# Main-phase reschedule: residual input double-buffered and updated in place, Toeplitz side table added to h per conv bank, and the second transpose moved to another PSUM pair

A Trainium2 kernel in raw Bass, reviewed for correctness before it was run.

## The reference

~~~python
import numpy as np
import jax
import jax.numpy as jnp
def _softmax(x, axis=-1):
    return jax.nn.softmax(x, axis=axis)
def _gelu(x):
    return jax.nn.gelu(x, approximate=True)
def _silu(x):
    return jax.nn.silu(x)
def _sigmoid(x):
    return jax.nn.sigmoid(x)
def _layernorm(x, axis=-1, eps=1e-05):
    m = jnp.mean(x, axis=axis, keepdims=True)
    v = jnp.var(x, axis=axis, keepdims=True)
    return (x - m) / jnp.sqrt(v + eps)
def _scatter_add(tgt, idx, src, axis=0):
    return tgt.at[idx].add(src)
def _segment_sum(src, seg, n):
    return jax.ops.segment_sum(src, seg, n)
kernel_name = 'mk_adaln_d1_jaxref_r4_92e646'
def setup_inputs(seed: int=0):
    np.random.seed(seed)
    _w = jnp.asarray
    def _L0_attn_setup():
        import jax, jax.numpy as jnp
        import numpy as np
        LN_EPS = 1e-05
        def _layernorm(x, w, b):
            mu = jnp.mean(x, axis=-1, keepdims=True)
            var = jnp.mean(jnp.square(x - mu), axis=-1, keepdims=True)
            return (x - mu) * jax.lax.rsqrt(var + LN_EPS) * w + b
        def _s4d(u, log_tau, log_dt, mix, D):
            B, C, T = u.shape
            tau = jax.nn.softplus(log_tau)
            dt = jax.nn.softplus(log_dt)
            t = jnp.arange(T, dtype=jnp.float32)
            E = jnp.exp(-(tau * dt)[:, None] * t[None, :])
            E = jax.lax.stop_gradient(E)
            K = mix @ E
            n = 2 * T
            Uf = jnp.fft.rfft(u, n=n, axis=-1)
            Kf = jnp.fft.rfft(K, n=n, axis=-1)
            y = jnp.fft.irfft(Uf * Kf[None], n=n, axis=-1)[..., :T]
            return y + D[None, :, None] * u
        key = jax.random.key(seed)
        ks = jax.random.split(key, 8)
        B, T, C, N = (4, 1024, 256, 64)
        H = 4 * C
        x = jax.random.normal(ks[0], (B, T, C), dtype=jnp.float32)
        log_tau = jnp.zeros((N,), dtype=jnp.float32)
        log_dt = jnp.zeros((), dtype=jnp.float32)
        mix = jax.random.normal(ks[1], (C, N), dtype=jnp.float32) * 0.02
        D = jnp.ones((C,), dtype=jnp.float32)
        norm1_w = jnp.ones((C,), dtype=jnp.float32)
        norm1_b = jnp.zeros((C,), dtype=jnp.float32)
        norm2_w = jnp.ones((C,), dtype=jnp.float32)
        norm2_b = jnp.zeros((C,), dtype=jnp.float32)
        fc1_w = jax.random.normal(ks[2], (H, C), dtype=jnp.float32) * 0.02
        fc1_b = jnp.zeros((H,), dtype=jnp.float32)
        fc2_w = jax.random.normal(ks[3], (C, H), dtype=jnp.float32) * 0.02
        fc2_b = jnp.zeros((C,), dtype=jnp.float32)
        return {'x': x, 'log_tau': log_tau, 'log_dt': log_dt, 'mix': mix, 'D': D, 'norm1_w': norm1_w, 'norm1_b': norm1_b, 'norm2_w': norm2_w, 'norm2_b': norm2_b, 'fc1_w': fc1_w, 'fc1_b': fc1_b, 'fc2_w': fc2_w, 'fc2_b': fc2_b}
    _L0_attn_in = _L0_attn_setup()
    def _L0_ffn_setup():
        import jax, jax.numpy as jnp
        import numpy as np
        D_MODEL = 256
        key = jax.random.key(seed)
        k_x, k_w, k_a1, k_a2 = jax.random.split(key, 4)
        x = jax.random.normal(k_x, (4, 512, D_MODEL), dtype=jnp.float32)
        weight = jax.random.normal(k_w, (D_MODEL, D_MODEL), dtype=jnp.float32) * 0.02
        aux_weight1 = jax.random.normal(k_a1, (D_MODEL, D_MODEL), dtype=jnp.float32) * 0.02
        aux_weight2 = jax.random.normal(k_a2, (D_MODEL, D_MODEL), dtype=jnp.float32) * 0.02
        bias = jnp.zeros((D_MODEL,), dtype=jnp.float32)
        return {'x': x, 'weight': weight, 'aux_weight1': aux_weight1, 'aux_weight2': aux_weight2, 'bias': bias}
    _L0_ffn_in = _L0_ffn_setup()
    _L0_c = _w((lambda *s: np.random.randn(*s).astype(np.float32) * 0.05)(4, 256))
    _L0_wmod = _w((lambda *s: np.random.randn(*s).astype(np.float32) * 0.05)(256, 6 * 256) * 256 ** (-0.5))
    _d = {'L0_attn_x': _L0_attn_in['x'], 'L0_attn_log_tau': _L0_attn_in['log_tau'], 'L0_attn_log_dt': _L0_attn_in['log_dt'], 'L0_attn_mix': _L0_attn_in['mix'], 'L0_attn_D': _L0_attn_in['D'], 'L0_attn_norm1_w': _L0_attn_in['norm1_w'], 'L0_attn_norm1_b': _L0_attn_in['norm1_b'], 'L0_attn_norm2_w': _L0_attn_in['norm2_w'], 'L0_attn_norm2_b': _L0_attn_in['norm2_b'], 'L0_attn_fc1_w': _L0_attn_in['fc1_w'], 'L0_attn_fc1_b': _L0_attn_in['fc1_b'], 'L0_attn_fc2_w': _L0_attn_in['fc2_w'], 'L0_attn_fc2_b': _L0_attn_in['fc2_b'], 'L0_ffn_weight': _L0_ffn_in['weight'], 'L0_ffn_aux_weight1': _L0_ffn_in['aux_weight1'], 'L0_ffn_aux_weight2': _L0_ffn_in['aux_weight2'], 'L0_ffn_bias': _L0_ffn_in['bias'], 'L0_c': _L0_c, 'L0_wmod': _L0_wmod}
    _x0 = _d['L0_attn_x']
    _d['L0_attn_x'] = jax.random.normal(jax.random.fold_in(jax.random.key(seed), 1), (4, 2048, 256), dtype=_x0.dtype)
    del _x0
    return _d
def reference(L0_attn_x, L0_attn_log_tau, L0_attn_log_dt, L0_attn_mix, L0_attn_D, L0_attn_norm1_w, L0_attn_norm1_b, L0_attn_norm2_w, L0_attn_norm2_b, L0_attn_fc1_w, L0_attn_fc1_b, L0_attn_fc2_w, L0_attn_fc2_b, L0_ffn_weight, L0_ffn_aux_weight1, L0_ffn_aux_weight2, L0_ffn_bias, L0_c, L0_wmod):
    def _L0_attn_ref(x, log_tau, log_dt, mix, D, norm1_w, norm1_b, norm2_w, norm2_b, fc1_w, fc1_b, fc2_w, fc2_b):
        import jax, jax.numpy as jnp
        import numpy as np
        LN_EPS = 1e-05
        def _layernorm(x, w, b):
            mu = jnp.mean(x, axis=-1, keepdims=True)
            var = jnp.mean(jnp.square(x - mu), axis=-1, keepdims=True)
            return (x - mu) * jax.lax.rsqrt(var + LN_EPS) * w + b
        def _s4d(u, log_tau, log_dt, mix, D):
            B, C, T = u.shape
            tau = jax.nn.softplus(log_tau)
            dt = jax.nn.softplus(log_dt)
            t = jnp.arange(T, dtype=jnp.float32)
            E = jnp.exp(-(tau * dt)[:, None] * t[None, :])
            E = jax.lax.stop_gradient(E)
            K = mix @ E
            n = 2 * T
            Uf = jnp.fft.rfft(u, n=n, axis=-1)
            Kf = jnp.fft.rfft(K, n=n, axis=-1)
            y = jnp.fft.irfft(Uf * Kf[None], n=n, axis=-1)[..., :T]
            return y + D[None, :, None] * u
        h = _layernorm(x, norm1_w, norm1_b)
        h2 = _s4d(jnp.swapaxes(h, 1, 2), log_tau, log_dt, mix, D)
        x = x + jnp.swapaxes(h2, 1, 2)
        g = _layernorm(x, norm2_w, norm2_b)
        g = jax.nn.gelu(g @ fc1_w.T + fc1_b, approximate=False)
        g = g @ fc2_w.T + fc2_b
        return x + g
    def _L0_ffn_ref(x, weight, aux_weight1, aux_weight2, bias):
        import jax, jax.numpy as jnp
        import numpy as np
        D_MODEL = 256
        h = jnp.einsum('btc,cd->btd', x, weight)
        h = jnp.einsum('btc,cd->btd', h, aux_weight1)
        h = jnp.einsum('btc,cd->btd', h, aux_weight2)
        return jnp.tanh(h + bias)
    x = L0_attn_x
    mod = (_silu(L0_c) @ L0_wmod).reshape(L0_c.shape[0], 6, 1, -1)
    sa, ca, ga, sb, cb, gb = (mod[:, 0], mod[:, 1], mod[:, 2], mod[:, 3], mod[:, 4], mod[:, 5])
    ga = (2 * (ga >= 0) - 1) * jnp.maximum(jnp.abs(ga), 0.25)
    gb = (2 * (gb >= 0) - 1) * jnp.maximum(jnp.abs(gb), 0.25)
    h = _layernorm(x, axis=-1) * (1 + ca) + sa
    x = x + ga * _L0_attn_ref(h, L0_attn_log_tau, L0_attn_log_dt, L0_attn_mix, L0_attn_D, L0_attn_norm1_w, L0_attn_norm1_b, L0_attn_norm2_w, L0_attn_norm2_b, L0_attn_fc1_w, L0_attn_fc1_b, L0_attn_fc2_w, L0_attn_fc2_b)
    h = _layernorm(x, axis=-1) * (1 + cb) + sb
    x = x + gb * _L0_ffn_ref(h, L0_ffn_weight, L0_ffn_aux_weight1, L0_ffn_aux_weight2, L0_ffn_bias)
    return x
_drawn_inputs = setup_inputs
def setup_inputs(seed=0):
    import zlib
    import numpy as np
    out = dict(_drawn_inputs(seed))
    spreads = {'L0_attn_log_tau': (0.0, 0.8),
     'L0_attn_D': (1.0, 0.2),
     'L0_attn_norm1_w': (1.0, 0.2),
     'L0_attn_norm1_b': (0.0, 0.311),
     'L0_attn_norm2_w': (1.0, 0.6),
     'L0_attn_norm2_b': (0.0, 2.0),
     'L0_attn_fc1_b': (0.0, 0.8),
     'L0_attn_fc2_b': (0.0, 0.345),
     'L0_ffn_bias': (0.0, 1.97)}
    factors = {'L0_ffn_weight': 7.9, 'L0_ffn_aux_weight1': 7.887, 'L0_ffn_aux_weight2': 7.879}
    for name, (base, spread) in spreads.items():
        noise = np.random.default_rng([zlib.crc32(name.encode()), seed]).standard_normal(out[name].shape)
        drawn = base * np.exp(spread * noise) if base else spread * noise
        out[name] = jnp.asarray(drawn.astype(out[name].dtype))
    for name, factor in factors.items():
        out[name] = (out[name] * factor).astype(out[name].dtype)
    return out
~~~

## The kernel before

This version passed the check below.

Parts that the change does not touch are left out, as marked.

~~~python
from contextlib import ExitStack
import concourse.bass as bass
from concourse import mybir
F32 = mybir.dt.float32
F32R = mybir.dt.float32r
ALU = mybir.AluOpType
ACT = mybir.ActivationFunctionType
P = 128
BANK = 512
EPS = 1e-5
GATE_MIN = 0.25
LOG1P_TERMS = 9
FC2_LAG = 3
HID_RING = 4
SLOT_CHANS = 16
SLOTS = 2
def adaln_block(nc, x, log_tau, log_dt, mix, D, n1w, n1b, n2w, n2b, fc1_w, fc1_b, fc2_w, fc2_b,
                w0, w1, w2, fbias, cond, wmod, out):
    B, T, C = x.shape
    N = mix.shape[1]
    HID = fc1_w.shape[0]
    G = T // P
    KB = C // P
    MB = HID // P
    HALF = P // 2
    TILES = G * B
    NMOD = wmod.shape[1] // C
    MOD_BANKS = NMOD * C // BANK
    SA, CA, GA, SB, CB, GB, GAB2 = range(NMOD + 1)
    BANK_CHANS = BANK // TILES
    CONV_BANKS = C // BANK_CHANS
# ... lines 32 to 34 left out
    with ExitStack() as ctx:
        def tile(stack, name, shape, dt=F32, side="left"):
            return stack.enter_context(nc.sbuf_tensor(name, shape, dt, side=side))
        def sem(name):
            return ctx.enter_context(nc.semaphore(name))
# ... lines 40 to 104 left out
        fc2_hi = tile(ctx, "fc2_hi", [P, MB, C], F32R, side="right")
        fc2_lo = tile(ctx, "fc2_lo", [P, MB, C], F32R, side="right")
        raw = ExitStack()
        w_raw = tile(raw, "w_raw", [P, 2, BANK], side="right")
        raw.close()
        conv.close()
        xr = tile(ctx, "xr", [P, B, C])
        s1 = tile(ctx, "s1", [P, B, C])
        x2 = tile(ctx, "x2", [P, B, C])
        zn = tile(ctx, "zn", [P, B, C])
        zf = tile(ctx, "zf", [P, B, C])
        tb = tile(ctx, "tb", [P, B, C])
        gT = tile(ctx, "gT", [P, KB, BANK])
        g_hi = tile(ctx, "g_hi", [P, KB, BANK], F32R)
        g_lo = tile(ctx, "g_lo", [P, KB, BANK], F32R)
        fT = tile(ctx, "fT", [P, KB, BANK])
        f_hi = tile(ctx, "f_hi", [P, KB, BANK], F32R)
        f_lo = tile(ctx, "f_lo", [P, KB, BANK], F32R)
# ... lines 123 to 125 left out
        ps = ctx.enter_context(nc.psum_tensor("ps", [P, 8, BANK], F32))
        acc, f1, tr, fo = (ps[:, 2 * i:2 * i + 2, :] for i in range(4))
        def by_batch(pair):
            return pair.rearrange("p a n -> p (a n)").rearrange("p (b c) -> p b c", c=C)
        mod_d = nc.dram_tensor("mod_d", (B, NMOD + 1, C), F32, kind="Internal").ap()
        toep_d = nc.dram_tensor("toep_d", (HALF, C, HALF), F32, kind="Internal").ap()
        x_g = x.rearrange("b (g p) c -> g p b c", p=P)
        out_g = out.rearrange("b (g p) c -> g p b c", p=P)
        cond_in, logs_in, wmod_in, mix_in, norm1_in = sem("cond_in"), sem("logs_in"), sem("wmod_in"), sem("mix_in"), sem("norm1_in")
        b2_in, ffn_in, columns_in, mod_out, k_out = sem("b2_in"), sem("ffn_in"), sem("columns_in"), sem("mod_out"), sem("k_out")
        a_in, gates_in, mod_columns_in = sem("a_in"), sem("gates_in"), sem("mod_columns_in")
        x_in = [sem("x_in0"), sem("x_in1")]
        toep_in = [sem(f"toep_in{s}") for s in range(SLOTS)]
        fc_in = [sem("fc_in0"), sem("fc_in1")]
        xr_in, stored = sem("xr_in"), sem("stored")
        tables_set, ident_set = sem("tables_set"), sem("ident_set")
        cond_exp, sil_step, log_exp, sp_step = sem("cond_exp"), sem("sil_step"), sem("log_exp"), sem("sp_step")
        mod_mm, mod_step, mod_rows = sem("mod_mm"), sem("mod_step"), sem("mod_rows")
        decay_done, mix_tr, mix_step, wz_tr, wz_done, dg_done = (sem("decay_done"), sem("mix_tr"), sem("mix_step"),
                                                                 sem("wz_tr"), sem("wz_done"), sem("dg_done"))
        k_mm, k_step, k_ready = sem("k_mm"), sem("k_step"), sem("k_ready")
        f_step, f_ready, p_mm, p_done = sem("f_step"), sem("f_ready"), sem("p_mm"), sem("p_done")
        ffn_tr, ffn_trd, ffn_mm, m12_done, wf_done, wf_split = (sem("ffn_tr"), sem("ffn_trd"), sem("ffn_mm"), sem("m12_done"),
                                                                sem("wf_done"), sem("wf_split"))
        bn_done = [sem("bn_x"), sem("bn_h")]
        parts_done = [sem("parts_x"), sem("parts_h")]
        mv_done = [sem("mv_x"), sem("mv_h")]
        ve_done = [sem("ve_x"), sem("ve_h")]
        rstd_done = [sem("rstd_x"), sem("rstd_h")]
        nmr_done = [sem("nmr_x"), sem("nmr_h")]
        z_done, za_done, h_done, zh_done = sem("z_done"), sem("za_done"), sem("h_done"), sem("zh_done")
        z_mm, st_done, y_mul, y_mm, y_added = sem("z_mm"), sem("st_done"), sem("y_mul"), sem("y_mm"), sem("y_added")
        conv_mm, conv_added = sem("conv_mm"), sem("conv_added")
        wt_tr, wt_hi, wt_lo = sem("wt_tr"), sem("wt_hi"), sem("wt_lo")
        x1_done, zn_done, zn_tr, gT_done, g_split = sem("x1_done"), sem("zn_done"), sem("zn_tr"), sem("gT_done"), sem("g_split")
        fc1_mm, gelu_done, hid_split, fc2_mm = sem("fc1_mm"), sem("gelu_done"), sem("hid_split"), sem("fc2_mm")
        g_hi_done, hid_hi_done, f_hi_done = sem("g_hi_done"), sem("hid_hi_done"), sem("f_hi_done")
        s1_done, s2_done, xg_done, x2_done = sem("s1_done"), sem("s2_done"), sem("xg_done"), sem("x2_done")
        zf_done, zf_tr, fT_done, f_split, f_mm = sem("zf_done"), sem("zf_tr"), sem("fT_done"), sem("f_split"), sem("f_mm")
        fb_done, tanh_done, gated, out_done = sem("fb_done"), sem("tanh_done"), sem("gated"), sem("out_done")
        def live(k):
            return not isinstance(k, int) or 0 <= k < G
        def after(k):
            return not isinstance(k, int) or k >= 0
        def sweep(eng, step, first, last, full_from, full_to):
            for t in range(first, full_from):
# ... lines 172 to 176 left out
                step(t, t % 2)
        STEPS = dict(first=-1, last=G + 1, full_from=2, full_to=G - 3)
        def group(t, k):
            return t[:, k, :, :] if isinstance(k, int) else t[:, bass.ds(k, 1), :, :].rearrange("p o b c -> p (o b) c")
        def dram_group(t, k):
            return t[k, :, :, :] if isinstance(k, int) else t[bass.ds(k, 1), :, :, :].rearrange("o p b c -> (o p) b c")
        def times_of(k):
            v = p_tab[:, k:k + 1, :] if isinstance(k, int) else p_tab[:, bass.ds(k, 1), :]
            return v.to_broadcast([P, B, C])
        def over_batches(t):
            return t.unsqueeze(1).to_broadcast([P, B, C])
        def column(v):
            return v.rearrange("(k p) -> p k", p=P)
        def spread(v, parts):
            return v.unsqueeze(0).to_broadcast([parts, v.shape[0]])
        POOL_TABLES = 14
        N_SP = LOG1P_TERMS + 9
        FC1_BANKS = KB * HID // BANK
        WEIGHT_BANKS = FC1_BANKS + MB * C // BANK
# ... lines 196 to 200 left out
        def _(sp):
            def load_x(k, par):
                sp.dma_start(xa[:, par, :, :], dram_group(x_g, k)).then_inc(x_in[par], 16)
            sp.dma_start(wm[:, :, :], wmod.rearrange("(k p) n -> p k n", p=P)).then_inc(wmod_in, 16)
            load_x(0, 0)
# ... lines 206 to 214 left out
            def rows(q, t, s):
                src = bass.AP(tensor=mod_d.tensor, offset=q * C, ap=[[0, P], [(NMOD + 1) * C, B], [1, C]])
                sp.dma_start(t[:, :, :], src).then_inc(s, 16)
            rows(CA, a_t, a_in)
            rows(SA, sa_t, a_in)
            for q, t in ((GA, ga_t), (GB, gb_t), (GAB2, gab2_t)):
                rows(q, t, gates_in)
            with nc.allow_non_contiguous_dma(reason="a few hundred words, once"):
                for q, t in ((CB, cb_c), (SB, sb_c)):
                    for k in range(KB):
                        src = bass.AP(tensor=mod_d.tensor, offset=q * C + k * P, ap=[[1, P], [(NMOD + 1) * C, B]])
                        sp.dma_start(t[:, k, :], src).then_inc(mod_columns_in, 16)
            sp.wait_ge(k_ready, 1)
            for k in range(KB):
                row = kpad[:, k, :]
                src = bass.AP(tensor=row.tensor, offset=row.offset + HALF - 1, ap=[row.ap[0], [-1, HALF], [1, HALF]])
                sp.dma_start(toep_d[:, k * P:(k + 1) * P, :].rearrange("s c t -> c s t"), src).then_inc(k_out, 16)
            def step_x(k, par):
                sp.wait_ge(h_done, k - 1)
                load_x(k, par)
            def load_toep(slot):
                ring = slot % SLOTS
                for half in range(2):
                    src = toep_d[:, slot * SLOT_CHANS:(slot + 1) * SLOT_CHANS, :]
                    sp.dma_start(toep[half * HALF:(half + 1) * HALF, ring, :, :], src).then_inc(toep_in[ring], 16)
            for k in range(2, 4):
                step_x(k, k % 2)
            sp.wait_ge(k_out, 16 * KB)
            sp.wait_ge(wf_split, 1)
            sp.wait_ge(p_done, G // B)
            for slot in range(SLOTS):
                load_toep(slot)
# ... lines 247 to 250 left out
            for q in range(WEIGHT_BANKS):
# ... lines 252 to 257 left out
                else:
                    m = (q - FC1_BANKS) * 2
                    src = fc2_w.rearrange("(k p) n -> p k n", p=P)[:, :, m * P:(m + 2) * P]
                    dst = w_raw[:, q % 2, :].rearrange("p (k n) -> p k n", k=KB)
                sp.dma_start(dst, src).then_inc(fc_in[q % 2], 16)
            for slot in range(SLOTS, C // SLOT_CHANS):
                sp.wait_ge(conv_mm, (slot - SLOTS + 1) * SLOT_CHANS // BANK_CHANS)
                load_toep(slot)
            def step(i, par):
                if live(i - 2):
                    sp.wait_ge(out_done, i - 1)
                    sp.dma_start(dram_group(out_g, i - 2), tb[:, :, :]).then_inc(stored, 16)
                if live(i):
                    if isinstance(i, int) and i == 0:
                        sp.wait_ge(conv_added, CONV_BANKS)
                    else:
                        sp.wait_ge(x2_done, i)
                    sp.dma_start(xr[:, :, :], dram_group(x_g, i)).then_inc(xr_in, 16)
            sweep(sp, step, **STEPS)
            sp.wait_ge(stored, 16 * G)
        @block.gpsimd
        def _(pool):
            steps = [0]
            def alone(ins):
# ... lines 282 to 303 left out
            assert steps[0] == POOL_TABLES
            def rsqrt(which, n, par):
                pool.wait_ge(ve_done[which], n)
                pool.tensor_tensor(rstd[:, which, par, :], ve[:, which, :], mhalf[:, :], ALU.pow) \
                    .then_inc(rstd_done[which], 1)
            def step(t, par):
# ... lines 310 to 312 left out
                if live(t):
                    rsqrt(1, t + 1, par)
                if live(k):
                    if isinstance(k, int) and k == 0:
                        pool.wait_ge(a_in, 32)
                    pool.wait_ge(z_done, k + 1)
                    pool.tensor_tensor(xa[:, 1 - par, :, :], xa[:, 1 - par, :, :], a_t[:, :, :], ALU.mult).then_inc(za_done, 1)
                    pool.wait_ge(za_done, k + 1)
                    pool.tensor_tensor(group(h, k), xa[:, 1 - par, :, :], sa_t[:, :, :], ALU.add).then_inc(h_done, 1)
            sweep(pool, step, **STEPS)
            def main(i, par):
                if live(i + 1):
                    if isinstance(i, int) and i == -1:
                        pool.wait_ge(conv_added, CONV_BANKS)
                        pool.wait_ge(p_done, G // B)
                        pool.wait_ge(gates_in, 48)
                    pool.tensor_tensor(group(h, i + 1), group(h, i + 1), times_of(i + 1), ALU.add).then_inc(x1_done, 1)
                if live(i - 2):
                    pool.wait_ge(tanh_done, i - 1)
                    pool.tensor_tensor(tb[:, :, :], tb[:, :, :], gb_t[:, :, :], ALU.mult).then_inc(gated, 1)
                if live(i + 1):
                    rsqrt(0, G + i + 2, 1 - par)
                if live(i - 1):
                    pool.wait_ge(s2_done, i)
                    pool.wait_ge(xg_done, i)
                    if after(i - 2):
                        pool.wait_ge(out_done, i - 1)
                    pool.tensor_tensor(x2[:, :, :], s1[:, :, :], xr[:, :, :], ALU.add).then_inc(x2_done, 1)
                    rsqrt(1, G + i, 1 - par)
                if live(i):
                    pool.wait_ge(xr_in, (i + 1) * 16)
                    pool.tensor_tensor(xr[:, :, :], xr[:, :, :], gab2_t[:, :, :], ALU.add).then_inc(xg_done, 1)
            sweep(pool, main, **STEPS)
        @block.scalar
        def _(act):
            with nc.allow_non_contiguous_dma(reason="columns of a few hundred words, once"):
                for k in range(KB):
                    act.dma_start(condT[:, k, :], cond[:, k * P:(k + 1) * P].rearrange("b p -> p b")).then_inc(cond_in, 16)
                act.dma_start(logs[top, 0:1], log_tau.unsqueeze(1)).then_inc(logs_in, 16)
                act.dma_start(logs[bot, 0:1], log_tau.unsqueeze(1)).then_inc(logs_in, 16)
                act.dma_start(logs[:, 1:2], bass.AP(tensor=log_dt.tensor, offset=0, ap=[[0, P], [1, 1]])).then_inc(logs_in, 16)
                for dup in range(2):
                    act.dma_start(mixn[:, :, dup, :], mix.rearrange("(k p) n -> p k n", p=P)).then_inc(mix_in, 16)
# ... lines 356 to 362 left out
            act.wait_ge(cond_in, 16 * KB)
            act.activation(sil[:, 0, :, :], condT[:, :, :], ACT.Exp, scale=-1.0).then_inc(cond_exp, 1)
            act.wait_ge(sp_step, 1)
            act.activation(spl[:, 1, :], spl[:, 0, :], ACT.Exp, scale=-1.0).then_inc(log_exp, 1)
            act.wait_ge(sp_step, N_SP)
            act.wait_ge(tables_set, POOL_TABLES)
# ... lines 369 to 372 left out
            act.activation(e_y[top, :], times[top, 2, :], ACT.Exp, scale=nega[top, 0:1])
            act.activation(e_y[bot, HALF:P], times[bot, 2, HALF:P], ACT.Exp, scale=nega[bot, 0:1]).then_inc(decay_done, 1)
            act.wait_ge(ffn_tr, 1)
            act.copy(wT[:, :, :, :].rearrange("p a k c -> p a (k c)"), fo).then_inc(ffn_trd, 1)
            act.wait_ge(ffn_mm, 1)
            act.copy(m12[:, :, :].rearrange("p k c -> p (k c)"), acc[:, 0, :]).then_inc(m12_done, 1)
            act.wait_ge(ffn_mm, 2)
            act.copy(wf[:, :, :].rearrange("p k c -> p (k c)"), acc[:, 1, :]).then_inc(wf_done, 1)
            for r in range(G // B):
                act.wait_ge(p_mm, r + 1)
                act.copy(p_tab[:, r * B:(r + 1) * B, :], by_batch((f1, fo)[r % 2])).then_inc(p_done, 1)
            def normed(out_of, in_of, which, par, done):
                for b in range(B):
                    last = act.activation(out_of[:, b, :], in_of[:, b, :], ACT.Identity,
                                          bias=nmr[:, which, par, b:b + 1], scale=rstd[:, which, par, b:b + 1])
                last.then_inc(done, 1)
            def step(t, par):
                if live(t - 1):
# ... lines 391 to 395 left out
                if live(t + 1):
                    act.wait_ge(nmr_done[0], t + 2)
                    normed(xa[:, 1 - par, :, :], xa[:, 1 - par, :, :], 0, 1 - par, z_done)
                if live(t):
                    if isinstance(t, int) and t == 0:
# ... lines 401 to 404 left out
                        act.wait_ge(wf_split, 1)
                        act.wait_ge(p_done, G // B)
                    act.wait_ge(nmr_done[1], t + 1)
                    normed(group(zh, t), group(h, t), 1, par, zh_done)
            sweep(act, step, **STEPS)
            act.wait_ge(y_added, G)
            for q, dst in enumerate(weight_banks(fc1_hi, fc2_hi)):
                act.wait_ge(wt_tr, q + 1)
                act.copy(dst, tr[:, q % 2, :]).then_inc(wt_hi, 1)
            act.wait_ge(conv_added, CONV_BANKS)
            def main(i, par):
                def gelu(m):
                    act.wait_ge(fc1_mm, i * MB + m + 1)
                    if m >= 2 or after(i - 1):
                        act.wait_ge(hid_split, i * MB + m - 1)
                    act.activation(gel[:, m % 2, :], f1[:, m % 2, :], ACT.Gelu, bias=fc1b_c[:, m:m + 1]).then_inc(gelu_done, 1)
                if live(i - 2):
                    act.wait_ge(fb_done, i - 1)
                    act.activation(tb[:, :, :], tb[:, :, :], ACT.Tanh).then_inc(tanh_done, 1)
                if live(i):
                    gelu(0)
                    gelu(1)
                if live(i + 1):
                    act.wait_ge(nmr_done[0], G + i + 2)
                    normed(zn, group(h, i + 1), 0, 1 - par, zn_done)
                if live(i):
                    for m in range(2, 5):
                        gelu(m)
                if live(i - 1):
                    act.wait_ge(nmr_done[1], G + i)
                    normed(zf, x2, 1, 1 - par, zf_done)
                if live(i):
                    gelu(5)
                if live(i - 1):
                    act.wait_ge(zf_tr, i)
                    if isinstance(i, int) and i == 1:
                        act.wait_ge(mod_columns_in, 16 * 2 * KB)
                    for k in range(KB):
                        for b in range(B):
                            last = act.activation(fT[:, k, b * P:(b + 1) * P], tr[:, k, b * P:(b + 1) * P], ACT.Identity,
                                                  bias=sb_c[:, k, b:b + 1], scale=cb_c[:, k, b:b + 1])
                    last.then_inc(fT_done, 1)
                if live(i):
                    gelu(6)
                    gelu(7)
                if live(i + 1):
                    act.wait_ge(zn_tr, i + 2)
                    if isinstance(i, int) and i == -1:
                        act.wait_ge(columns_in, 64)
                    for k in range(KB):
                        last = act.activation(gT[:, k, :], tr[:, k, :], ACT.Identity,
                                              bias=n2b_c[:, k:k + 1], scale=n2w_c[:, k:k + 1])
                    last.then_inc(gT_done, 1)
            sweep(act, main, **STEPS)
        @block.vector
        def _(v):
            v.wait_ge(cond_exp, 1)
            v.tensor_scalar(sil[:, 0, :, :], sil[:, 0, :, :], 1.0, None, ALU.add).then_inc(sil_step, 1)
            v.wait_ge(sil_step, 1)
            v.reciprocal(sil[:, 1, :, :], sil[:, 0, :, :]).then_inc(sil_step, 1)
            v.wait_ge(sil_step, 2)
            v.tensor_tensor(sil[:, 0, :, :], sil[:, 1, :, :], condT[:, :, :], ALU.mult).then_inc(sil_step, 1)
            done = [0]
            def chain(ins):
                done[0] += 1
                ins.then_inc(sp_step, 1)
                v.wait_ge(sp_step, done[0])
            absx, y, den, s, s2, q, pos = (spl[:, i, :] for i in range(7))
            v.wait_ge(logs_in, 48)
# ... lines 474 to 503 left out
            v.wait_ge(b2_in, 16)
            v.tensor_tensor(modr[:, GAB2, :], modr[:, GA, :], b2r[:, :], ALU.mult).then_inc(mod_rows, 1)
            v.wait_ge(mix_tr, 1)
            v.wait_ge(norm1_in, 80)
            mixps = f1[:, 1, 0:C]
            v.tensor_tensor(mixw[:, :], mixps, n1w_t[:, :], ALU.mult)
            v.tensor_tensor(mixb[top, :], mixps[top, :], n1b_t[top, :], ALU.mult)
            v.tensor_tensor(mixb[HALF:HALF + 1, :], drow[HALF:HALF + 1, :], n1b_t[HALF:HALF + 1, :], ALU.mult).then_inc(mix_step, 1)
            v.wait_ge(wz_tr, 1)
            v.tensor_copy(w_z[:, :], tr[:, 0, 0:P]).then_inc(wz_done, 1)
            v.wait_ge(decay_done, 1)
            v.wait_ge(ident_set, 1)
            v.tensor_scalar(d_g[:, :], ident[top, :], decay[top, 2, 1:2], None, ALU.mult).then_inc(dg_done, 1)
            v.tensor_tensor(dcol[:, 0, :], dcol[:, 0, :], dcol[:, 1, :], ALU.mult).then_inc(k_step, 1)
            v.wait_ge(k_mm, 1)
            v.tensor_copy(kpad[:, :, HALF - 1:P - 1], tr[:, 1, 0:P].rearrange("p (k d) -> p k d", k=KB)).then_inc(k_step, 1)
            v.wait_ge(k_step, 2)
            v.tensor_tensor(kpad[:, :, HALF - 1], kpad[:, :, HALF - 1], dcol[:, 0, :], ALU.add).then_inc(k_ready, 1)
            v.tensor_tensor_scan(f_first[:, :], ones[top, :], decay[top, 0, :], 0.0, ALU.mult, ALU.add).then_inc(f_step, 1)
            v.wait_ge(f_step, 1)
            v.tensor_scalar(gk[:, 0, 0:G], decay[top, 2, 0:G], f_first[:, P - 1:P], None, ALU.mult).then_inc(f_step, 1)
            v.wait_ge(f_step, 2)
            v.tensor_tensor_scan(gk[:, 1, 1:G + 1], ones[top, 0:G], gk[:, 0, 0:G], 0.0, ALU.mult, ALU.add)
            v.tensor_tensor(f_all[top, :, :], f_first[:, :].unsqueeze(1).to_broadcast([HALF, G, P]),
                            decay[top, 2, 0:G].unsqueeze(2).to_broadcast([HALF, G, P]), ALU.mult).then_inc(f_step, 1)
            v.wait_ge(f_step, 3)
            v.tensor_tensor(f_all[top, :, :], f_all[top, :, :],
                            gk[:, 1, 0:G].unsqueeze(2).to_broadcast([HALF, G, P]), ALU.add).then_inc(f_ready, 1)
            v.wait_ge(wf_done, 1)
            v.tensor_copy(wf_hi[:, :, :], wf[:, :, :]).then_inc(f_step, 1)
            v.wait_ge(f_step, 4)
            v.tensor_tensor(wf_lo[:, :, :], wf[:, :, :], wf_hi[:, :, :].bitcast(F32), ALU.subtract).then_inc(wf_split, 1)
            def statistics(src, which, n):
                for b in range(B):
                    last = v.bn_stats(bn[:, which, b, :], src[:, b, :])
# ... lines 539 to 543 left out
                v.tensor_tensor(apart, m0, m1, ALU.subtract)
                v.scalar_tensor_tensor(spread_, s0, C * EPS, s1_, ALU.add, ALU.add).then_inc(parts_done[which], 1)
                v.wait_ge(parts_done[which], n)
                v.scalar_tensor_tensor(apart, apart, 0.25, apart, ALU.mult, ALU.mult).then_inc(mv_done[which], 1)
                v.wait_ge(mv_done[which], n)
                v.scalar_tensor_tensor(ve[:, which, :], spread_, 1.0 / C, apart, ALU.mult, ALU.add) \
                    .then_inc(ve_done[which], 1)
            def shift(which, n, par):
                v.wait_ge(rstd_done[which], n)
                v.scalar_tensor_tensor(nmr[:, which, par, :], mv[:, which, 0, :], -0.5, rstd[:, which, par, :],
                                       ALU.mult, ALU.mult).then_inc(nmr_done[which], 1)
            def step(t, par):
                if live(t + 1):
# ... lines 557 to 568 left out
                if live(t - 1):
                    v.wait_ge(st_done, t)
                    if after(t - 2):
                        v.wait_ge(y_mm, t - 1)
                    v.tensor_tensor(ym[:, :, :], st[:, 1 - par, :, :], over_batches(mixw[:, :]), ALU.mult).then_inc(y_mul, 1)
                if live(t):
                    shift(1, t + 1, par)
                if live(t - 2):
                    v.wait_ge(y_mm, t - 1)
                    v.tensor_tensor(group(h, t - 2), group(h, t - 2), by_batch(f1), ALU.add).then_inc(y_added, 1)
            sweep(v, step, **STEPS)
            def low_part(lo, whole, hi, done):
                v.tensor_tensor(lo, whole, hi.bitcast(F32), ALU.subtract).then_inc(done, 1)
            for q, (lo, hi) in enumerate(zip(weight_banks(fc1_lo, fc2_lo), weight_banks(fc1_hi, fc2_hi))):
                v.wait_ge(wt_hi, q + 1)
                low_part(lo, tr[:, q % 2, :], hi, wt_lo)
            for n in range(CONV_BANKS):
                v.wait_ge(conv_mm, n + 1)
                hc = h[:, :, :, n * BANK_CHANS:(n + 1) * BANK_CHANS].rearrange("p g b c -> p (g b) c")
                bank = ps[:, n % 4, :].rearrange("p (c t) -> p t c", t=TILES)
                v.tensor_tensor(hc, hc, bank, ALU.add).then_inc(conv_added, 1)
            def main(i, par):
                def split_hidden(m):
                    ring = m % HID_RING
                    v.wait_ge(gelu_done, i * MB + m + 1)
                    if m >= HID_RING or after(i - 1):
                        v.wait_ge(fc2_mm, i * MB + m + 1 - HID_RING)
                    v.tensor_copy(hid_hi[:, ring, :], gel[:, m % 2, :]).then_inc(hid_hi_done, 1)
                    v.wait_ge(hid_hi_done, i * MB + m + 1)
                    low_part(hid_lo[:, ring, :], gel[:, m % 2, :], hid_hi[:, ring, :], hid_split)
                if live(i - 1):
                    v.wait_ge(fc2_mm, i * MB)
                    if after(i - 2):
                        v.wait_ge(x2_done, i - 1)
                    v.tensor_tensor(s1[:, :, :], by_batch(acc), group(h, i - 1), ALU.add).then_inc(s1_done, 1)
                if live(i - 2):
                    v.wait_ge(f_mm, i - 1)
                    if after(i - 3):
                        v.wait_ge(stored, 16 * (i - 2))
                    v.tensor_tensor(tb[:, :, :], by_batch(fo), over_batches(fb_t[:, :]), ALU.add).then_inc(fb_done, 1)
                if live(i - 1):
                    v.wait_ge(s1_done, i)
                    v.tensor_tensor(s1[:, :, :], s1[:, :, :], ga_t[:, :, :], ALU.mult).then_inc(s2_done, 1)
                if live(i):
                    split_hidden(0)
                if live(i + 1):
                    v.wait_ge(x1_done, i + 2)
                    statistics(group(h, i + 1), 0, G + i + 2)
                if live(i - 2):
                    v.wait_ge(gated, i - 1)
                    v.tensor_tensor(tb[:, :, :], tb[:, :, :], x2[:, :, :], ALU.add).then_inc(out_done, 1)
                if live(i):
                    split_hidden(1)
                if live(i + 1):
                    shift(0, G + i + 2, 1 - par)
                if live(i):
                    split_hidden(2)
                    split_hidden(3)
                if live(i - 1):
                    v.wait_ge(x2_done, i)
                    statistics(x2, 1, G + i)
                    shift(1, G + i, 1 - par)
                if live(i):
                    for m in range(4, 7):
                        split_hidden(m)
                if live(i - 1):
                    v.wait_ge(fT_done, i)
                    v.tensor_copy(f_hi[:, :, :], fT[:, :, :]).then_inc(f_hi_done, 1)
                    v.wait_ge(f_hi_done, i)
                    low_part(f_lo[:, :, :], fT[:, :, :], f_hi[:, :, :], f_split)
                if live(i):
                    split_hidden(7)
                if live(i + 1):
                    v.wait_ge(gT_done, i + 2)
                    if after(i):
                        v.wait_ge(fc1_mm, (i + 1) * MB)
                    v.tensor_copy(g_hi[:, :, :], gT[:, :, :]).then_inc(g_hi_done, 1)
                    v.wait_ge(g_hi_done, i + 2)
                    low_part(g_lo[:, :, :], gT[:, :, :], g_hi[:, :, :], g_split)
            v.wait_ge(columns_in, 64)
            sweep(v, main, **STEPS)
        @block.tensor
        def _(pe):
            def mm(o, lhs, rhs, start, stop):
                return pe.matmul(o, lhs, rhs, start=start, stop=stop)
            pe.wait_ge(sil_step, 3)
            pe.wait_ge(wmod_in, 16)
# ... lines 656 to 664 left out
            pe.wait_ge(decay_done, 1)
            pe.transpose(tr[:, 0, 0:P], decay[:, 1, :], ident[:, :]).then_inc(wz_tr, 1)
            pe.wait_ge(mix_step, 1)
            for k in range(KB):
# ... lines 669 to 687 left out
            for r in range(G // B):
                if r >= 2:
                    pe.wait_ge(p_done, r - 1)
                for b in range(B):
                    last = mm(by_batch((f1, fo)[r % 2])[:, b, :], f_all[0:HALF + 1, r * B + b, :], mixb[0:HALF + 1, :], True, True)
                last.then_inc(p_mm, 1)
            def step(t, par):
                if live(t - 1):
# ... lines 696 to 698 left out
                    else:
                        pe.wait_ge(p_done, G // B)
                    for b in range(B):
                        last = mm(by_batch(f1)[:, b, :], e_y[:, :], ym[:, b, :], True, True)
# ... lines 703 to 727 left out
            for c in range(C):
                ring, place = c // SLOT_CHANS % SLOTS, c % SLOT_CHANS
                n = c // BANK_CHANS
                if place == 0:
                    pe.wait_ge(toep_in[ring], 32 * (c // SLOT_CHANS // SLOTS + 1))
                if c % BANK_CHANS == 0 and n >= 4:
                    pe.wait_ge(conv_added, n - 3)
                col = c % BANK_CHANS * TILES
                for half in (top, bot):
                    last = mm(ps[half, n % 4, col:col + TILES], toep[half, ring, place, :],
                              zh[half, :, :, c].rearrange("p g b -> p (g b)"), True, True)
                if c % BANK_CHANS == BANK_CHANS - 1:
                    last.then_inc(conv_mm, 1)
            def transposes(src, ready, n, done):
                pe.wait_ge(ready, n)
                for k in range(KB):
                    for b in range(B):
                        last = pe.transpose(tr[:, k, b * P:(b + 1) * P], src[:, b, k * P:(k + 1) * P], ident[:, :])
                last.then_inc(done, 1)
            def main(i, par):
                def fc1(m):
                    if m == 0:
                        pe.wait_ge(g_split, i + 1)
                    if m >= 2 or after(i - 1):
                        pe.wait_ge(gelu_done, i * MB + m - 1)
                    terms = [(w, g, k) for k in range(KB) for w, g in ((fc1_hi, g_hi), (fc1_hi, g_lo), (fc1_lo, g_hi))]
# ... lines 754 to 756 left out
                def fc2(m):
                    ring = m % HID_RING
                    pe.wait_ge(hid_split, i * MB + m + 1)
                    if m == 0 and after(i - 1):
                        pe.wait_ge(s1_done, i)
                    for b in range(B):
                        for n, (w, g) in enumerate(((fc2_hi, hid_hi), (fc2_lo, hid_hi), (fc2_hi, hid_lo))):
                            last = pe.matmul(by_batch(acc)[:, b, :], g[:, ring, b * P:(b + 1) * P], w[:, m, :],
                                             start=m == 0 and n == 0 and b % 2 == 0, stop=m == MB - 1 and n == 2,
                                             skip_group_check=True)
                    last.then_inc(fc2_mm, 1)
                if live(i):
                    for m in range(6):
                        fc1(m)
                        if m >= FC2_LAG:
                            fc2(m - FC2_LAG)
                if live(i - 1):
                    if after(i):
                        pe.wait_ge(gT_done, i + 1) if live(i) else None
                    transposes(zf, zf_done, i, zf_tr)
                if live(i):
                    for m in range(6, MB):
                        fc1(m)
                        fc2(m - FC2_LAG)
                if live(i + 1):
                    if live(i - 1):
                        pe.wait_ge(fT_done, i)
                    transposes(zn, zn_done, i + 2, zn_tr)
                if live(i):
                    for m in range(MB - FC2_LAG, MB):
                        fc2(m)
                if live(i - 1):
                    pe.wait_ge(f_split, i)
                    if after(i - 2):
                        pe.wait_ge(fb_done, i - 1)
                    for b in range(B):
                        terms = [(g, w, k) for k in range(KB) for g, w in ((f_hi, wf_hi), (f_hi, wf_lo), (f_lo, wf_hi))]
                        for n, (g, w, k) in enumerate(terms):
                            last = mm(by_batch(fo)[:, b, :], g[:, k, b * P:(b + 1) * P], w[:, k, :], n == 0, n == len(terms) - 1)
                    last.then_inc(f_mm, 1)
            pe.wait_ge(conv_added, CONV_BANKS)
            pe.wait_ge(wt_lo, WEIGHT_BANKS)
            sweep(pe, main, **STEPS)
_INS = ["L0_attn_x", "L0_attn_log_tau", "L0_attn_log_dt", "L0_attn_mix", "L0_attn_D", "L0_attn_norm1_w", "L0_attn_norm1_b",
        "L0_attn_norm2_w", "L0_attn_norm2_b", "L0_attn_fc1_w", "L0_attn_fc1_b", "L0_attn_fc2_w", "L0_attn_fc2_b",
        "L0_ffn_weight", "L0_ffn_aux_weight1", "L0_ffn_aux_weight2", "L0_ffn_bias", "L0_c", "L0_wmod"]
def kernel(**inputs):
# ... lines 804 to 809 left out
    for name in _INS:
# ... lines 811 to 814 left out
        args.append(nc.dram_tensor(f"in_{name}_dram", a.shape, _mybir.dt.from_np(a.dtype), kind="ExternalInput").ap())
    shape = inputs["L0_attn_x"].shape
    args.append(nc.dram_tensor("out_0_dram", shape, _mybir.dt.float32, kind="ExternalOutput").ap())
# ... lines 818 to 821 left out
~~~

## The change

The change shortens the per-group critical path of the main sweep. `xr` becomes a two-slot ring that is prefetched earlier and also holds the second residual in place, so `x2` disappears at the same SBUF cost. The `p_tab` addition leaves the sweep and runs on GpSimd behind each finished conv bank. The transposes of `zf` go to `fo` instead of sharing `tr` with those of `zn`, and the Scalar, Vector and GpSimd work is reordered to fit.

~~~diff
--- before.py
+++ after.py
@@ -107,11 +107,10 @@
         raw = ExitStack()
         w_raw = tile(raw, "w_raw", [P, 2, BANK], side="right")
         raw.close()
         conv.close()
-        xr = tile(ctx, "xr", [P, B, C])
+        xr = tile(ctx, "xr", [P, 2, B, C])
         s1 = tile(ctx, "s1", [P, B, C])
-        x2 = tile(ctx, "x2", [P, B, C])
         zn = tile(ctx, "zn", [P, B, C])
         zf = tile(ctx, "zf", [P, B, C])
         tb = tile(ctx, "tb", [P, B, C])
         gT = tile(ctx, "gT", [P, KB, BANK])
@@ -136,9 +135,9 @@
         a_in, gates_in, mod_columns_in = sem("a_in"), sem("gates_in"), sem("mod_columns_in")
         x_in = [sem("x_in0"), sem("x_in1")]
         toep_in = [sem(f"toep_in{s}") for s in range(SLOTS)]
         fc_in = [sem("fc_in0"), sem("fc_in1")]
-        xr_in, stored = sem("xr_in"), sem("stored")
+        xr_in, stored = [sem("xr_in0"), sem("xr_in1")], sem("stored")
         tables_set, ident_set = sem("tables_set"), sem("ident_set")
         cond_exp, sil_step, log_exp, sp_step = sem("cond_exp"), sem("sil_step"), sem("log_exp"), sem("sp_step")
         mod_mm, mod_step, mod_rows = sem("mod_mm"), sem("mod_step"), sem("mod_rows")
         decay_done, mix_tr, mix_step, wz_tr, wz_done, dg_done = (sem("decay_done"), sem("mix_tr"), sem("mix_step"),
@@ -154,11 +153,11 @@
         rstd_done = [sem("rstd_x"), sem("rstd_h")]
         nmr_done = [sem("nmr_x"), sem("nmr_h")]
         z_done, za_done, h_done, zh_done = sem("z_done"), sem("za_done"), sem("h_done"), sem("zh_done")
         z_mm, st_done, y_mul, y_mm, y_added = sem("z_mm"), sem("st_done"), sem("y_mul"), sem("y_mm"), sem("y_added")
-        conv_mm, conv_added = sem("conv_mm"), sem("conv_added")
+        conv_mm, conv_added, p_added = sem("conv_mm"), sem("conv_added"), sem("p_added")
         wt_tr, wt_hi, wt_lo = sem("wt_tr"), sem("wt_hi"), sem("wt_lo")
-        x1_done, zn_done, zn_tr, gT_done, g_split = sem("x1_done"), sem("zn_done"), sem("zn_tr"), sem("gT_done"), sem("g_split")
+        zn_done, zn_tr, gT_done, g_split = sem("zn_done"), sem("zn_tr"), sem("gT_done"), sem("g_split")
         fc1_mm, gelu_done, hid_split, fc2_mm = sem("fc1_mm"), sem("gelu_done"), sem("hid_split"), sem("fc2_mm")
         g_hi_done, hid_hi_done, f_hi_done = sem("g_hi_done"), sem("hid_hi_done"), sem("f_hi_done")
         s1_done, s2_done, xg_done, x2_done = sem("s1_done"), sem("s2_done"), sem("xg_done"), sem("x2_done")
         zf_done, zf_tr, fT_done, f_split, f_mm = sem("zf_done"), sem("zf_tr"), sem("fT_done"), sem("f_split"), sem("f_mm")
@@ -179,11 +178,10 @@
         def group(t, k):
             return t[:, k, :, :] if isinstance(k, int) else t[:, bass.ds(k, 1), :, :].rearrange("p o b c -> p (o b) c")
         def dram_group(t, k):
             return t[k, :, :, :] if isinstance(k, int) else t[bass.ds(k, 1), :, :, :].rearrange("o p b c -> (o p) b c")
-        def times_of(k):
-            v = p_tab[:, k:k + 1, :] if isinstance(k, int) else p_tab[:, bass.ds(k, 1), :]
-            return v.to_broadcast([P, B, C])
+        def conv_chans(n):
+            return slice(n * BANK_CHANS, (n + 1) * BANK_CHANS)
         def over_batches(t):
             return t.unsqueeze(1).to_broadcast([P, B, C])
         def column(v):
             return v.rearrange("(k p) -> p k", p=P)
@@ -269,11 +267,9 @@
                     sp.dma_start(dram_group(out_g, i - 2), tb[:, :, :]).then_inc(stored, 16)
                 if live(i):
                     if isinstance(i, int) and i == 0:
                         sp.wait_ge(conv_added, CONV_BANKS)
-                    else:
-                        sp.wait_ge(x2_done, i)
-                    sp.dma_start(xr[:, :, :], dram_group(x_g, i)).then_inc(xr_in, 16)
+                    sp.dma_start(xr[:, par, :, :], dram_group(x_g, i)).then_inc(xr_in[par], 16)
             sweep(sp, step, **STEPS)
             sp.wait_ge(stored, 16 * G)
         @block.gpsimd
         def _(pool):
@@ -319,30 +315,35 @@
                     pool.tensor_tensor(xa[:, 1 - par, :, :], xa[:, 1 - par, :, :], a_t[:, :, :], ALU.mult).then_inc(za_done, 1)
                     pool.wait_ge(za_done, k + 1)
                     pool.tensor_tensor(group(h, k), xa[:, 1 - par, :, :], sa_t[:, :, :], ALU.add).then_inc(h_done, 1)
             sweep(pool, step, **STEPS)
+            pool.wait_ge(p_done, G // B)
+            for n in range(CONV_BANKS):
+                hc = h[:, :, :, conv_chans(n)]
+                pool.wait_ge(conv_added, n + 1)
+                pool.tensor_tensor(hc, hc, p_tab[:, :, conv_chans(n)].unsqueeze(2).to_broadcast([P, G, B, BANK_CHANS]),
+                                   ALU.add).then_inc(p_added, 1)
+            pool.wait_ge(gates_in, 48)
             def main(i, par):
-                if live(i + 1):
-                    if isinstance(i, int) and i == -1:
-                        pool.wait_ge(conv_added, CONV_BANKS)
-                        pool.wait_ge(p_done, G // B)
-                        pool.wait_ge(gates_in, 48)
-                    pool.tensor_tensor(group(h, i + 1), group(h, i + 1), times_of(i + 1), ALU.add).then_inc(x1_done, 1)
+                if live(i - 1):
+                    pool.wait_ge(s2_done, i)
+                    pool.wait_ge(xg_done, i)
+                    pool.tensor_tensor(xr[:, 1 - par, :, :], s1[:, :, :], xr[:, 1 - par, :, :], ALU.add).then_inc(x2_done, 1)
                 if live(i - 2):
                     pool.wait_ge(tanh_done, i - 1)
                     pool.tensor_tensor(tb[:, :, :], tb[:, :, :], gb_t[:, :, :], ALU.mult).then_inc(gated, 1)
+                if live(i - 1):
+                    rsqrt(1, G + i, 1 - par)
                 if live(i + 1):
                     rsqrt(0, G + i + 2, 1 - par)
-                if live(i - 1):
-                    pool.wait_ge(s2_done, i)
-                    pool.wait_ge(xg_done, i)
-                    if after(i - 2):
-                        pool.wait_ge(out_done, i - 1)
-                    pool.tensor_tensor(x2[:, :, :], s1[:, :, :], xr[:, :, :], ALU.add).then_inc(x2_done, 1)
-                    rsqrt(1, G + i, 1 - par)
-                if live(i):
-                    pool.wait_ge(xr_in, (i + 1) * 16)
-                    pool.tensor_tensor(xr[:, :, :], xr[:, :, :], gab2_t[:, :, :], ALU.add).then_inc(xg_done, 1)
+                if live(i):
+                    if isinstance(i, int):
+                        pool.wait_ge(xr_in[par], (i // 2 + 1) * 16)
+                    elif par == 0:
+                        pool.wait_ge(xr_in[0], i * 8 + 16)
+                    else:
+                        pool.wait_ge(xr_in[1], i * 8 + 8)
+                    pool.tensor_tensor(xr[:, par, :, :], xr[:, par, :, :], gab2_t[:, :, :], ALU.add).then_inc(xg_done, 1)
             sweep(pool, main, **STEPS)
         @block.scalar
         def _(act):
             with nc.allow_non_contiguous_dma(reason="columns of a few hundred words, once"):
@@ -417,37 +418,41 @@
                     act.wait_ge(fc1_mm, i * MB + m + 1)
                     if m >= 2 or after(i - 1):
                         act.wait_ge(hid_split, i * MB + m - 1)
                     act.activation(gel[:, m % 2, :], f1[:, m % 2, :], ACT.Gelu, bias=fc1b_c[:, m:m + 1]).then_inc(gelu_done, 1)
+                def channel_modulated(k):
+                    for b in range(B):
+                        last = act.activation(fT[:, k, b * P:(b + 1) * P], fo[:, k, b * P:(b + 1) * P], ACT.Identity,
+                                              bias=sb_c[:, k, b:b + 1], scale=cb_c[:, k, b:b + 1])
+                    last.then_inc(fT_done, 1)
+                if live(i):
+                    gelu(0)
                 if live(i - 2):
                     act.wait_ge(fb_done, i - 1)
                     act.activation(tb[:, :, :], tb[:, :, :], ACT.Tanh).then_inc(tanh_done, 1)
                 if live(i):
-                    gelu(0)
-                    gelu(1)
+                    for m in range(1, 4):
+                        gelu(m)
+                if live(i - 1):
+                    act.wait_ge(nmr_done[1], G + i)
+                    normed(zf, xr[:, 1 - par, :, :], 1, 1 - par, zf_done)
+                if live(i):
+                    gelu(4)
+                    gelu(5)
                 if live(i + 1):
                     act.wait_ge(nmr_done[0], G + i + 2)
                     normed(zn, group(h, i + 1), 0, 1 - par, zn_done)
                 if live(i):
-                    for m in range(2, 5):
-                        gelu(m)
-                if live(i - 1):
-                    act.wait_ge(nmr_done[1], G + i)
-                    normed(zf, x2, 1, 1 - par, zf_done)
-                if live(i):
-                    gelu(5)
+                    gelu(6)
                 if live(i - 1):
                     act.wait_ge(zf_tr, i)
                     if isinstance(i, int) and i == 1:
                         act.wait_ge(mod_columns_in, 16 * 2 * KB)
-                    for k in range(KB):
-                        for b in range(B):
-                            last = act.activation(fT[:, k, b * P:(b + 1) * P], tr[:, k, b * P:(b + 1) * P], ACT.Identity,
-                                                  bias=sb_c[:, k, b:b + 1], scale=cb_c[:, k, b:b + 1])
-                    last.then_inc(fT_done, 1)
-                if live(i):
-                    gelu(6)
+                    channel_modulated(0)
+                if live(i):
                     gelu(7)
+                if live(i - 1):
+                    channel_modulated(1)
                 if live(i + 1):
                     act.wait_ge(zn_tr, i + 2)
                     if isinstance(i, int) and i == -1:
                         act.wait_ge(columns_in, 64)
@@ -583,9 +588,9 @@
                 v.wait_ge(wt_hi, q + 1)
                 low_part(lo, tr[:, q % 2, :], hi, wt_lo)
             for n in range(CONV_BANKS):
                 v.wait_ge(conv_mm, n + 1)
-                hc = h[:, :, :, n * BANK_CHANS:(n + 1) * BANK_CHANS].rearrange("p g b c -> p (g b) c")
+                hc = h[:, :, :, conv_chans(n)].rearrange("p g b c -> p (g b) c")
                 bank = ps[:, n % 4, :].rearrange("p (c t) -> p t c", t=TILES)
                 v.tensor_tensor(hc, hc, bank, ALU.add).then_inc(conv_added, 1)
             def main(i, par):
                 def split_hidden(m):
@@ -600,52 +605,51 @@
                     v.wait_ge(fc2_mm, i * MB)
                     if after(i - 2):
                         v.wait_ge(x2_done, i - 1)
                     v.tensor_tensor(s1[:, :, :], by_batch(acc), group(h, i - 1), ALU.add).then_inc(s1_done, 1)
+                    v.wait_ge(s1_done, i)
+                    v.tensor_tensor(s1[:, :, :], s1[:, :, :], ga_t[:, :, :], ALU.mult).then_inc(s2_done, 1)
                 if live(i - 2):
                     v.wait_ge(f_mm, i - 1)
                     if after(i - 3):
                         v.wait_ge(stored, 16 * (i - 2))
                     v.tensor_tensor(tb[:, :, :], by_batch(fo), over_batches(fb_t[:, :]), ALU.add).then_inc(fb_done, 1)
-                if live(i - 1):
-                    v.wait_ge(s1_done, i)
-                    v.tensor_tensor(s1[:, :, :], s1[:, :, :], ga_t[:, :, :], ALU.mult).then_inc(s2_done, 1)
                 if live(i):
                     split_hidden(0)
-                if live(i + 1):
-                    v.wait_ge(x1_done, i + 2)
-                    statistics(group(h, i + 1), 0, G + i + 2)
+                if live(i - 1):
+                    v.wait_ge(x2_done, i)
+                    statistics(xr[:, 1 - par, :, :], 1, G + i)
+                if live(i):
+                    split_hidden(1)
                 if live(i - 2):
                     v.wait_ge(gated, i - 1)
-                    v.tensor_tensor(tb[:, :, :], tb[:, :, :], x2[:, :, :], ALU.add).then_inc(out_done, 1)
-                if live(i):
-                    split_hidden(1)
+                    v.tensor_tensor(tb[:, :, :], tb[:, :, :], xr[:, par, :, :], ALU.add).then_inc(out_done, 1)
+                if live(i - 1):
+                    shift(1, G + i, 1 - par)
+                if live(i):
+                    split_hidden(2)
+                if live(i + 1):
+                    statistics(group(h, i + 1), 0, G + i + 2)
+                if live(i):
+                    split_hidden(3)
                 if live(i + 1):
                     shift(0, G + i + 2, 1 - par)
                 if live(i):
-                    split_hidden(2)
-                    split_hidden(3)
-                if live(i - 1):
-                    v.wait_ge(x2_done, i)
-                    statistics(x2, 1, G + i)
-                    shift(1, G + i, 1 - par)
-                if live(i):
-                    for m in range(4, 7):
+                    for m in range(4, 8):
                         split_hidden(m)
                 if live(i - 1):
-                    v.wait_ge(fT_done, i)
+                    v.wait_ge(fT_done, KB * i)
                     v.tensor_copy(f_hi[:, :, :], fT[:, :, :]).then_inc(f_hi_done, 1)
                     v.wait_ge(f_hi_done, i)
                     low_part(f_lo[:, :, :], fT[:, :, :], f_hi[:, :, :], f_split)
-                if live(i):
-                    split_hidden(7)
                 if live(i + 1):
                     v.wait_ge(gT_done, i + 2)
                     if after(i):
                         v.wait_ge(fc1_mm, (i + 1) * MB)
                     v.tensor_copy(g_hi[:, :, :], gT[:, :, :]).then_inc(g_hi_done, 1)
                     v.wait_ge(g_hi_done, i + 2)
                     low_part(g_lo[:, :, :], gT[:, :, :], g_hi[:, :, :], g_split)
+            v.wait_ge(p_added, CONV_BANKS)
             v.wait_ge(columns_in, 64)
             sweep(v, main, **STEPS)
         @block.tensor
         def _(pe):
@@ -737,13 +741,13 @@
                     last = mm(ps[half, n % 4, col:col + TILES], toep[half, ring, place, :],
                               zh[half, :, :, c].rearrange("p g b -> p (g b)"), True, True)
                 if c % BANK_CHANS == BANK_CHANS - 1:
                     last.then_inc(conv_mm, 1)
-            def transposes(src, ready, n, done):
+            def transposes(dst, src, ready, n, done):
                 pe.wait_ge(ready, n)
                 for k in range(KB):
                     for b in range(B):
-                        last = pe.transpose(tr[:, k, b * P:(b + 1) * P], src[:, b, k * P:(k + 1) * P], ident[:, :])
+                        last = pe.transpose(dst[:, k, b * P:(b + 1) * P], src[:, b, k * P:(k + 1) * P], ident[:, :])
                 last.then_inc(done, 1)
             def main(i, par):
                 def fc1(m):
                     if m == 0:
@@ -770,26 +774,24 @@
                         fc1(m)
                         if m >= FC2_LAG:
                             fc2(m - FC2_LAG)
                 if live(i - 1):
-                    if after(i):
-                        pe.wait_ge(gT_done, i + 1) if live(i) else None
-                    transposes(zf, zf_done, i, zf_tr)
+                    if after(i - 2):
+                        pe.wait_ge(fb_done, i - 1)
+                    transposes(fo, zf, zf_done, i, zf_tr)
                 if live(i):
                     for m in range(6, MB):
                         fc1(m)
                         fc2(m - FC2_LAG)
                 if live(i + 1):
-                    if live(i - 1):
-                        pe.wait_ge(fT_done, i)
-                    transposes(zn, zn_done, i + 2, zn_tr)
+                    if after(i):
+                        pe.wait_ge(gT_done, i + 1)
+                    transposes(tr, zn, zn_done, i + 2, zn_tr)
                 if live(i):
                     for m in range(MB - FC2_LAG, MB):
                         fc2(m)
                 if live(i - 1):
                     pe.wait_ge(f_split, i)
-                    if after(i - 2):
-                        pe.wait_ge(fb_done, i - 1)
                     for b in range(B):
                         terms = [(g, w, k) for k in range(KB) for g, w in ((f_hi, wf_hi), (f_hi, wf_lo), (f_lo, wf_hi))]
                         for n, (g, w, k) in enumerate(terms):
                             last = mm(by_batch(fo)[:, b, :], g[:, k, b * P:(b + 1) * P], w[:, k, :], n == 0, n == len(terms) - 1)
~~~

## The check

The check is the build for the chip, then a run in the instruction-level simulator with its race detector on. The run must end, and the outputs must be finite and agree with the reference within bounds. The ways it can end:

A. it passes
B. a data race: two accesses to the same memory (SBUF, PSUM or DRAM) that nothing orders, a PSUM bank conflict among them
C. a semaphore race: a wait that different increments can meet, or an increment or clear that is not ordered with a wait and can change what the wait sees
D. deadlock or hang: instructions wait on each other for ever, whether the build finds the cycle, the simulator stops, or the run times out
E. NaN or inf turns up in an output or on the way
F. wrong values: finite, but they differ from the reference by more than the check allows
G. a read of memory that was never written or still holds another tile's data, or an access out of bounds
H. the build refuses the kernel: no space, an operand or instruction that the hardware rules do not allow, or a check of the builder such as low-precision accumulation
I. the chip stops the program with an error

## The review, before the run

Constants: B=4, C=256, G=16, KB=2, MB=8, BANK_CHANS=8, CONV_BANKS=32. The sweep runs i from -1 to 17.

**`xr` ring.** SP writes slot `par` for group i. The previous occupant is group i-2.
- Its last reader is Vector's `tb + xr[:, par, :, :]`, which posts `out_done` i-1. SP executes `sp.wait_ge(out_done, i - 1)` before the load whenever i ≥ 2.
- Scalar's `normed(zf, ...)` read is covered too: `out_done` follows `gated`, then `tanh_done`, and the tanh comes later in Scalar's order.
- Groups 0 and 1 have no previous occupant. Both loads follow `conv_added` 32, so the closed conv tiles underneath are finished.

**`xr_in` counts.** Even groups need (i/2+1)·16 = `i * 8 + 16`. Odd groups need ((i-1)/2+1)·16 = `i * 8 + 8`. Both match the dynamic branch. Group 14 waits for 128, which is eight loads. The load of group i+2 starts only after group i is consumed, so one DMA per semaphore is in flight.

**In-place x2.** GpSimd waits `s2_done` i and `xg_done` i, then writes `xr[:, 1 - par]`. Vector reads after `x2_done` i, and Scalar reads after `nmr_done[1]`. Vector overwrites `s1` only after `x2_done` i-1. Parity holds: group i-2 sits in slot `par`.

**`p_tab` added per bank.** GpSimd waits `p_done` and `conv_added` n+1, then updates eight channels of `h`. Vector meanwhile writes the next eight, which are interleaved but disjoint bytes. The earlier version already had two `mixn[:, :, dup, :]` loads with interleaved extents in flight, so interleaving itself is probably tolerated. Vector waits `p_added` 32 before main. Scalar's reads of `h` follow through `nmr_done[0]`. The operands have three free dimensions (16, 4, 8, with a zero step in `p_tab`); VectorE/GpSimd `tensor_tensor` takes 3-D patterns.

**`ga_t` ordering.** `x1_done`, which used to carry `gates_in` to Vector, is gone, and `p_added` precedes `pool.wait_ge(gates_in, 48)`. Vector first reads `ga_t` at i=1. At i=-1 its `shift(0, ...)` waits on `rstd_done[0]` from an `rsqrt` issued after the gates wait. The order survives.

**PSUM `fo`.**
- The transposes wait `fb_done` i-1, so Vector's read is over.
- Scalar's `channel_modulated` reads after `zf_tr` i.
- The FFN matmuls overwrite after `f_split` i, which needs `fT_done` 2i. Two increments per group match `KB * i`.
- Each FFN accumulation chain finishes before the next start in its bank. This is the Trainium skill's zero-region rule (PSUM — Partial Sum Buffer).

**PSUM `tr`.** `zn` transposes wait `gT_done` i+1, posted in step i-1. At i=-1 the earlier `wt_lo` wait covers it.

**Single buffers.**
- `fT` is rewritten after `zf_tr` i, which follows PE's wait on `f_split` i-1.
- `f_hi` is rewritten after `f_mm` i-1.
- `gT` is rewritten after `zn_tr`, behind `g_split` i+1.
- `ve` and `mv` finish statistics then shift for one `which` before reuse.

**Deadlock, one full trip.**
- `s1`/`s2` and `fb` need only step i-1 work.
- gelu(0), then tanh, then `gated` precede Vector's output add.
- `split_hidden(1)` needs gelu(1), which follows the tanh; `fb_done` is already posted.
- `rsqrt(1)` follows statistics 1, and `rsqrt(0)` follows statistics 0, in the same order on GpSimd and Vector.
- gelu(4) waits behind `zf`, whose shift precedes `split_hidden(4)`. gelu(6) waits behind `zn`, whose shift also precedes it.
- PE's `zf` transposes sit before fc1(6), and Scalar's wait on `zf_tr` comes after gelu(6).
- GpSimd's `xr_in` wait is last in its step, after everything `out_done` needs.

**Edges.** At i=15 no `zn` work is live. i=16 needs `fc2_mm` 128, `nmr_done[1]` 32 and `fT_done` 32. i=17 needs `f_mm` 16 and `stored` 240. All are reachable.

**Space and numerics.** `xr` grows by 4 KiB per partition and `x2` frees 4 KiB. The order of the sums is unchanged.

Least trusted: the GpSimd update of `h` beside Vector's conv writes, for detector granularity and the wider operand.

A 86%, B 5%, C 1%, D 3%, E 0.5%, F 1.5%, G 1%, H 1.5%, I 0.5%
Forecast: A.

## The result

The version passed the check.

## Why

The run settles that the build accepted the kernel, the race detector stayed silent, the run ended and the outputs agreed. The reasons below come from reading the code. None of the slips described was run.

**`xr` as a ring.** Slot `par` receives group i while it last held group i-2.
- The last use of group i-2 is Vector's `tb[:, :, :], xr[:, par, :, :], ALU.add`, which posts `out_done`. SP runs `sp.wait_ge(out_done, i - 1)` before the load.
- Dropping `sp.wait_ge(x2_done, i)` is therefore safe. With one slot it would not have been.

**Two `xr_in` semaphores.** Groups 0 and 1 are both loaded without an `out_done` wait, so two loads can be in flight.
- On one shared semaphore, a wait for 16 could be met by parts of both loads. The Trainium skill (DMA: Bandwidth & Descriptors) reports stale data from that pattern.
- With one semaphore per slot, `i * 8 + 16` and `i * 8 + 8` equal 16 times the loads issued to that slot.

**Order of the statistics.** Vector now does statistics 1, `shift(1, ...)`, statistics 0, `shift(0, ...)`. GpSimd issues `rsqrt(1, ...)` before `rsqrt(0, ...)`.
- Suppose GpSimd had kept the old order of the two `rsqrt` calls alone. It would wait in `rsqrt(0, ...)` for `ve_done[0]`, which Vector posts after `shift(1, ...)`.
- Vector would meanwhile sit in `shift(1, ...)`, waiting for the `rstd_done[1]` that GpSimd posts later. That is a deadlock at any step where both groups are live.

**`fo` shared by the `zf` transposes and the FFN product.**
- PE waits `fb_done` i-1 before the transposes, so Vector has finished reading the previous product.
- The product then overwrites `fo` after `f_split` i, which Vector posts after `v.wait_ge(fT_done, KB * i)`.
- Scalar posts `fT_done` twice per group, so the factor `KB` is needed. A wait for `i` would be met too early. Vector could read the second half of `fT` before it is written, and PE could overwrite `fo` while Scalar still reads it.

**`p_tab` added per conv bank.**
- GpSimd waits `conv_added` n+1 and then touches the eight channels Vector has finished. Vector's next bank lies in other bytes.
- Vector enters its sweep only after `v.wait_ge(p_added, CONV_BANKS)`, with 32 increments posted. Without that wait, the first `statistics(group(h, i + 1), ...)` would race with the adds, since `x1_done` is gone.
- The sums keep their order: convolution first, then the table.

**Memory under the new `xr`.** SP's first load waits only for `conv_added` 32, and GpSimd may still be reading `p_tab` and `h` then. The earlier version read both inside its sweep, after `xr` and `s1` were in use, and passed. `xr` grows by 4 KiB per partition and `x2` frees 4 KiB, so the tiles after `s1` keep their places and only `s1` moves.

**Gate rows.** `ga_t` reaches Vector safely. GpSimd's `pool.wait_ge(gates_in, 48)` precedes the first `rsqrt(0, ...)` of the sweep, and Vector waits for that result before it reads `ga_t`.

**Not settled.** The check says nothing about speed, and the body of `sweep` and some allocations are left out above. How finely the detector tracks the interleaved channels is known only from the pass.

## On a chip

A simulator pass leaves open whether the new order is faster, for instance what table loads around the Tanh between `gelu(0)` and `gelu(1)` cost; the skill page on ScalarE puts each switch to a different set at about 2.66 µs, but nothing shown says whether Gelu and Tanh share one. It also leaves open whether the outputs stay within the bounds on a chip. For the interleaved writes to `h` by GpSimd and Vector, the code shows disjoint bytes, but nothing shown is a chip run of that pattern.

## The review in hindsight

The forecast was right. The deciding step was walking one full trip across the engines, in particular noticing that `rsqrt(1)` and `rsqrt(0)` come in the same order on GpSimd and Vector, together with the `xr_in` arithmetic and `KB * i`. It also followed `gates_in` to Vector through `rstd_done[0]` after `x1_done` had gone, which is an easy order to lose.

One point is left unstated. The review says of the first `xr` loads that they "follow `conv_added` 32, so the closed conv tiles underneath are finished". As before the change, GpSimd still reads `p_tab` and updates `h` past that point, so `conv_added` alone does not end the reads of those two tiles. What closes the point is that the earlier version read both inside its sweep, with `xr` and `s1` in use, so neither can lie under the new `xr`, which takes the places of both.

The place named as least trusted, GpSimd's update of `h` beside Vector's writes, caused no trouble.

## What to carry to other kernels

When work moves between engines or within a loop body, compare the order of each request with the order of its answer on every pair of engines, because swapping two waits on one side alone can be enough for a deadlock.
When one increment per trip becomes several, rescale every wait on that semaphore. When a buffer becomes a ring with two loads in flight, give each slot its own DMA semaphore.
When a semaphore is removed, list what else it ordered by the way and find the path that now carries each of those orders.
